# A change to a kernel

A Trainium2 kernel in raw Bass. Each change is traced through the code before it is run; then its result is given, and at the end why.

## The inputs

From the reference program:

~~~python
kernel_name = 'mk_dlrm_tower_d1_rec_r8_291c66'
~~~

The reference program's inputs, by name, type and shape:

~~~text
dense_ctx: float32 [512, 16]
ids: int32 [512, 39]
tbl_0: float32 [12500, 16]
tbl_1: float32 [12500, 16]
tbl_2: float32 [1000, 16]
tbl_3: float32 [1250, 16]
tbl_4: float32 [12500, 16]
tbl_5: float32 [125000, 16]
tbl_6: float32 [1000, 16]
tbl_7: float32 [1250, 16]
tbl_8: float32 [1250, 16]
tbl_9: float32 [1000, 16]
tbl_10: float32 [1250, 16]
tbl_11: float32 [1000, 16]
tbl_12: float32 [12500, 16]
tbl_13: float32 [12500, 16]
tbl_14: float32 [12500, 16]
tbl_15: float32 [1250, 16]
tbl_16: float32 [1000, 16]
tbl_17: float32 [12500, 16]
tbl_18: float32 [1000, 16]
tbl_19: float32 [125000, 16]
tbl_20: float32 [12500, 16]
tbl_21: float32 [1250, 16]
tbl_22: float32 [12500, 16]
tbl_23: float32 [125000, 16]
tbl_24: float32 [125000, 16]
tbl_25: float32 [1250, 16]
tbl_26: float32 [1000, 16]
tbl_27: float32 [1250, 16]
tbl_28: float32 [1000, 16]
tbl_29: float32 [1250, 16]
tbl_30: float32 [125000, 16]
tbl_31: float32 [1250, 16]
tbl_32: float32 [12500, 16]
tbl_33: float32 [125000, 16]
tbl_34: float32 [1000, 16]
tbl_35: float32 [1250, 16]
tbl_36: float32 [125000, 16]
tbl_37: float32 [12500, 16]
tbl_38: float32 [12500, 16]
W_top1: float32 [272, 512]
b_top1: float32 [512]
W_top2: float32 [512, 256]
b_top2: float32 [256]
W_top3: float32 [256, 1]
L0_rec_w0: float32 [39, 39, 128]
L0_rec_w1: float32 [39, 64, 128]
L0_rec_w2: float32 [39, 64, 128]
L0_rec_b0: float32 [128]
L0_rec_b1: float32 [128]
L0_rec_b2: float32 [128]
~~~

## The kernel

This version passes the check below. Parts that the changes do not touch are left out, as marked.

~~~python
from contextlib import ExitStack
import numpy as np
import concourse.bass as bass
from concourse import mybir
P = 128
B = 512
F = 39
D = 16
S = 128
HALF = S // 2
DENSE = 16
H1, H2 = 512, 256
CB = 32
N = CB * D
NCH = B // CB
QUAD = 32
FPT = P // QUAD
GAT = -(-F // FPT)
LAST = (F - FPT * (GAT - 1)) * QUAD
GBUF = 3
BLOCK = P // 16
STEP = 17
COPIES = 7
DELTAS = (F + 1) // 2
DPT = P // F
T0 = -(-DELTAS // DPT)
R0 = DPT * F
R0_LAST = (DPT - (DPT * T0 - DELTAS)) * F
G0 = -(-T0 // 2)
G1 = GAT
RING = 8
HRING = 4
EARLY = 6
LAST_EARLY = 4
RELU0_AFTER = (3, 3, 3)
PIECES = ((0, 3), (3, 6), (6, 10))
SPLIT = {"L0": (1,), "L2": (0, 1, 2, 5, 6, 8), "L1": (1, 2, 3, 5, 6, 7, 9)}
THROUGH_PSUM = (("L2", 2), ("L1", 2), ("L1", 6), ("L2", 6))
BASE_AFTER = ("L2", 9)
FIRST_GATHERS = {("L0", 1): 7, ("L1", 9): 3}
FIRST_CUTS = ((0, 2), (2, 4), (4, T0))
GATHERS_AFTER = {("L0", 0): 2, ("L2", 1): 3, ("L1", 2): 1, ("L1", 4): 1, ("L1", 8): 1, ("L2", 6): 2}
ALU = mybir.AluOpType
ACT = mybir.ActivationFunctionType
AX = mybir.AxisListType
# ... lines 46 to 48 left out
def early_of(i):
    return LAST_EARLY if i == NCH - 1 else EARLY
def stages_of(i):
    out = []
    early = early_of(i)
    if i < NCH:
        out.append((i, "L0", range(G0)))
    if i >= 1:
        out.append((i - 1, "L2", range(early)))
    if i < NCH:
        out.append((i, "L1", range(G1)))
    if i >= 1:
        out.append((i - 1, "L2", range(early, G1)))
    return out
def finish_order(kind, gs):
    out = []
    for g in gs:
        if g not in SPLIT[kind]:
            out.append(g)
        if g - 1 in gs and g - 1 in SPLIT[kind]:
            out.append(g - 1)
    if gs[-1] in SPLIT[kind]:
        out.append(gs[-1])
    return out
STAGES = [x for i in range(NCH + 1) for x in stages_of(i)]
ORDER = [(c, kind, g) for c, kind, gs in STAGES for g in gs]
NUMBER = {x: n + 1 for n, x in enumerate(ORDER)}
DONE = {x: n + 1 for n, x in enumerate((c, kind, g) for c, kind, gs in STAGES for g in finish_order(kind, gs))}
SPLITS = [x for x in ORDER if x[2] in SPLIT[x[1]]]
SPLIT_NUMBER = {x: n + 1 for n, x in enumerate(SPLITS)}
POOL_NUMBER = {x: n + 1 for n, x in enumerate(x for x in SPLITS if x[1:] not in THROUGH_PSUM)}
TILED_NUMBER = {x: n + 1 for n, x in enumerate(x for x in SPLITS if x[1:] in THROUGH_PSUM)}
RINGED = [x for x in ORDER if x not in TILED_NUMBER]
PROD_NUMBER = {x: n + 1 for n, x in enumerate(RINGED)}
def tiled_behind(c, kind, g, places):
    n = NUMBER[c, kind, g] - 1 - places
    return ORDER[n] if n >= 0 and ORDER[n] in TILED_NUMBER else None
def tiles_until(i):
    return sum(1 for j in range(i + 1) for c, kind, gs in stages_of(j) for g in gs if (c, kind, g) in TILED_NUMBER)
def products_of(c, kind, gs):
    whole_ones = [PROD_NUMBER[c, kind, g] for g in gs if (c, kind, g) in PROD_NUMBER]
    tiled = [TILED_NUMBER[c, kind, g] for g in gs if (c, kind, g) in TILED_NUMBER]
    return max(whole_ones, default=0), max(tiled, default=0)
def slot(c, kind, g):
    return (PROD_NUMBER[c, kind, g] - 1) % RING
def split_slot(c, kind, g):
    return (SPLIT_NUMBER[c, kind, g] - 1) % HRING
def shape_of(kind, g):
    if kind == "L0":
        return (R0_LAST, 1) if g == G0 - 1 else (R0, 2)
    return P, 2
def whole(kind):
    return [g for g in range(G1) if g not in SPLIT[kind]]
def gathers_after(i, kind, g):
    return FIRST_GATHERS.get((kind, g), 0) if i == 0 else GATHERS_AFTER.get((kind, g), 0)
def stage_end(c, kind):
    return max(DONE[c, kind, g] for g in range(G0 if kind == "L0" else G1))
def tower_kernel(nc, ids, offsets, table, w0a, w0b, w1, w1_split, w2, w2_split, biases, wt1, bt1, wt2, bt2, wt3, ctxT, out):
    with ExitStack() as ctx:
        def sb(name, shape, dt=F32):
            return ctx.enter_context(nc.sbuf_tensor(name, shape, dt))
        def psum(name, shape, dt=F32):
            return ctx.enter_context(nc.psum_tensor(name, shape, dt))
        def sem(name):
            return ctx.enter_context(nc.semaphore(name))
        ids_sb = sb("ids_sb", [P, NCH, GAT], I32)
        offsets_sb = sb("offsets_sb", [P, GAT], I32)
        index = sb("index", [P, NCH, GAT], I32)
        gat = sb("gat", [P, GBUF, GAT, D])
        x0_dram = nc.dram_tensor("x0_rows", [NCH, COPIES * F, N], F32, kind="Internal")
        x0base = sb("x0base", [R0, N])
        spread0 = sb("spread0", [P, T0, N])
        spread = sb("spread", [P, 2, G1, N])
# ... lines 122 to 124 left out
        high_w = {k: sb(f"high_w_{k}", [P, 2 * len(SPLIT[k]), S], F32R) for k in SPLIT}
        low_w = {k: sb(f"low_w_{k}", [P, 2 * len(SPLIT[k]), S], F32R) for k in SPLIT}
        wide1, wide2 = 2 * len(SPLIT["L1"]) * S, 2 * len(SPLIT["L2"]) * S
        n1, n2 = -(-wide1 // N), -(-wide2 // N)
        w1_part = spread[:, 1, 0:n1, :].rearrange("p g n -> p (g n)")[:, 0:wide1]
        w2_part = spread[:, 1, n1:n1 + n2, :].rearrange("p g n -> p (g n)")[:, 0:wide2]
        bias_sb = sb("bias_sb", [S, 3])
        prod = sb("prod", [P, RING, 2, N])
        w0_mirror = prod[0:R0, 0, :, :].rearrange("p k n -> p (k n)")[:, 0:T0 * S]
        high = sb("high", [P, HRING, 2, N], F32R)
        low = sb("low", [P, HRING, 2, N], F32R)
        r01 = sb("r01", [P, N])
        r2 = sb("r2", [P, N])
        logit01 = sb("logit01", [P, B])
        logit2 = sb("logit2", [P, B])
        ctx_sb = sb("ctx_sb", [DENSE, B])
        wt1_sb = sb("wt1_sb", [P, 2, H1])
        wt1c_sb = sb("wt1c_sb", [DENSE, H1])
        bt1_sb = sb("bt1_sb", [P, H1 // P])
        wt2_sb = sb("wt2_sb", [P, H1 // P, H2])
        bt2_sb = sb("bt2_sb", [P, H2 // P])
        wt3_sb = sb("wt3_sb", [P, H2 // P])
        y_sb = sb("y_sb", [1, B])
        h1 = spread0[:, 0:H1 // P, :]
        h2 = spread0[:, H1 // P:H1 // P + H2 // P, :]
        scratch = psum("scratch", [P, 2, N])
        base = scratch[:, 0, :]
        x1 = psum("x1", [P, 2, N])
        x2 = psum("x2", [P, 2, N])
        z01 = psum("z01", [P, N])
        z2 = psum("z2", [P, N])
        h1_sum = (z01, x1[:, 0, :], x1[:, 1, :], x2[:, 1, :])
        h2_sum = (base, x2[:, 0, :])
        ids_in = sem("ids_in")
# ... lines 159 to 163 left out
        top_in = sem("top_in")
# ... lines 165 to 170 left out
        spread0_in = sem("spread0_in")
        spread_in = [[sem(f"spread_in{p}_{b}") for b in range(2)] for p in range(len(PIECES))]
        w0_folded = sem("w0_folded")
        high_w_ready = sem("high_w_ready")
        low_w_ready = sem("low_w_ready")
        prod_done = sem("prod_done")
        high_ready = sem("high_ready")
        pool_low = sem("pool_low")
        tile_prod = sem("tile_prod")
        tile_high = sem("tile_high")
        tile_low = sem("tile_low")
        mm_done = sem("mm_done")
        x1_ready = sem("x1_ready")
        x2_ready = sem("x2_ready")
        r0_ready = sem("r0_ready")
# ... lines 186 to 198 left out
        def _(sp):
            def store_x0(c):
                sp.wait_ge(gathered[c % GBUF], 16 * GAT * (c // GBUF + 1))
                done = x0_stored[c % 2]
                full = GAT - 1
                for at in (0, F):
                    first = x0_dram[c, at:at + 1, 0:1]
                    sp.dma_start(bass.AP(first.tensor, first.offset, [[D, P], [FPT * N, full], [1, D]]),
                                 gat[:, c % GBUF, 0:full, :]).then_inc(done, 16)
                    tail = x0_dram[c, at + FPT * full:at + FPT * full + 1, 0:1]
                    sp.dma_start(bass.AP(tail.tensor, tail.offset, [[D, LAST], [1, D]]),
                                 gat[0:LAST, c % GBUF, full, :]).then_inc(done, 16)
            def repeat_x0(c):
                sp.wait_ge(x0_stored[c % 2], 64 * (c // 2 + 1))
                row = x0_dram[c, 0:1, 0:1]
                to = x0_dram[c, 2 * F:2 * F + 1, 0:1]
                sp.dma_start(bass.AP(to.tensor, to.offset, [[N, F], [F * N, COPIES - 2], [1, N]]),
                             bass.AP(row.tensor, row.offset, [[N, F], [0, COPIES - 2], [1, N]])
                             ).then_inc(x0_copied[c % 2], 16)
            def load_base(c, js=range(DPT)):
                sp.wait_ge(x0_stored[c % 2], 64 * (c // 2 + 1))
                if c >= 1:
                    sp.wait_ge(base_ready, c)
                for j in js:
                    row = x0_dram[c, (F - j * T0) % F:(F - j * T0) % F + 1, 0:1]
                    sp.dma_start(x0base[j * F:(j + 1) * F, :], bass.AP(row.tensor, row.offset, [[N, F], [1, N]])
                                 ).then_inc(base_in, 16)
            def load_first(at, end, done, js):
                row = x0_dram[0, at:at + 1, 0:1]
                for j in js:
                    sp.dma_start(spread0[j * F:(j + 1) * F, at:end, :].rearrange("p t n -> p (t n)"),
                                 bass.AP(row.tensor, row.offset, [[N, F], [1, (end - at) * N]])).then_inc(done, 16)
            def load_spread0(c):
                sp.wait_ge(prod_done, PROD_NUMBER[c - 1, "L0", G0 - 1])
                sp.wait_ge(x0_copied[c % 2], 16 * (c // 2 + 1))
                row = x0_dram[c, 0:1, 0:1]
                sp.dma_start(spread0[:, :, :].rearrange("p t n -> p (t n)"),
                             bass.AP(row.tensor, row.offset, [[N, P], [1, T0 * N]])).then_inc(spread0_in, 16)
            def load_spread(c, p):
                at, end = PIECES[p]
                sp.wait_ge(x0_copied[c % 2], 16 * (c // 2 + 1))
                if c == 1 and p == 0:
                    sp.wait_ge(low_w_ready, 3)
                if c >= 2:
                    ringed, tiled = products_of(c - 2, "L2", range(at, end))
                    sp.wait_ge(prod_done, ringed)
                    if tiled:
                        sp.wait_ge(tile_prod, tiled)
                row = x0_dram[c, at:at + 1, 0:1]
                src = bass.AP(row.tensor, row.offset, [[STEP * N, P // BLOCK], [0, BLOCK], [1, (end - at) * N]])
                sp.dma_start(spread[:, c % 2, at:end, :].rearrange("p g n -> p (g n)"), src
                             ).then_inc(spread_in[p][c % 2], 16)
# ... lines 251 to 261 left out
            for n, (at, end) in enumerate(FIRST_CUTS):
                load_first(at, end, spread0_first[n], (0, 1))
                if n == 0:
                    repeat_x0(0)
            for p in range(len(PIECES)):
                load_spread(0, p)
            store_x0(1)
            load_base(1)
            repeat_x0(1)
            load_spread0(1)
            for p in range(len(PIECES)):
                load_spread(1, p)
            sp.dma_start(wt1_sb[:, :, :], wt1[0:2 * P, :].rearrange("(t p) n -> p t n", p=P)).then_inc(top_in, 16)
            sp.dma_start(wt1c_sb[:, :], wt1[2 * P:, :]).then_inc(top_in, 16)
            sp.dma_start(bt1_sb[:, :], bt1).then_inc(top_in, 16)
            sp.dma_start(wt2_sb[:, :, :], wt2.rearrange("(t p) n -> p t n", p=P)).then_inc(top_in, 16)
            sp.dma_start(bt2_sb[:, :], bt2).then_inc(top_in, 16)
            sp.dma_start(wt3_sb[:, :], wt3).then_inc(top_in, 16)
            sp.dma_start(ctx_sb[:, :], ctxT).then_inc(top_in, 16)
            store_x0(2)
            for i in range(1, NCH - 1):
                repeat_x0(i + 1)
                load_base(i + 1)
                load_spread0(i + 1)
                for p in range(len(PIECES)):
                    load_spread(i + 1, p)
                if i + 2 < NCH:
                    store_x0(i + 2)
            sp.wait_ge(y_ready, 1)
            sp.dma_start(out.rearrange("b o -> o b"), y_sb[:, :]).then_inc(out_written, 16)
            sp.wait_ge(out_written, 16)
        @block.gpsimd
        def _(pool):
            def gather(c, j):
                if j == 0 and c >= GBUF:
                    old = c - GBUF
                    pool.wait_ge(x0_stored[old % 2], 64 * (old // 2 + 1))
                rows = LAST if j == GAT - 1 else P
                pool.indirect_dma_start(
                    out=gat[0:rows, c % GBUF, j, :], out_offset=None, in_=table,
                    in_offset=bass.IndirectOffsetOnAxis(ap=index[0:rows, c, j:j + 1], axis=0),
                ).then_inc(gathered[c % GBUF], 16)
            def take_low(c, kind, g):
                pool.wait_ge(high_ready, POOL_NUMBER[c, kind, g])
                rows, k = shape_of(kind, g)
                h = split_slot(c, kind, g)
                pool.tensor_tensor(low[0:rows, h, 0:k, :], prod[0:rows, slot(c, kind, g), 0:k, :],
                                   high[0:rows, h, 0:k, :].bitcast(F32), ALU.subtract).then_inc(pool_low, 1)
            pool.wait_ge(ids_in, 32)
            pool.tensor_tensor(index[:, :, :], ids_sb[:, :, :],
                               offsets_sb[:, :].unsqueeze(1).to_broadcast([P, NCH, GAT]), ALU.add
                               ).then_inc(index_ready, 1)
            pool.wait_ge(index_ready, 1)
            for c in range(2):
                for j in range(GAT):
                    gather(c, j)
            for i in range(NCH + 1):
                ahead = [(i + 2, j) for j in range(GAT)] if i + 2 < NCH else []
                for c, kind, gs in stages_of(i):
                    for g in gs:
                        if (c, kind, g) in POOL_NUMBER:
                            take_low(c, kind, g)
                        for _ in range(gathers_after(i, kind, g)):
                            if ahead:
                                gather(*ahead.pop(0))
                assert not ahead
        @block.scalar
        def _(act):
            def split_weights(kind, rows, w):
                act.activation(high_w[kind][0:rows, :, :].rearrange("p t s -> p (t s)"), w, ACT.Copy
                               ).then_inc(high_w_ready, 1)
            def load_first():
                act.wait_ge(x0_stored[0], 64)
                j = DPT - 1
                row = x0_dram[0, F - j * T0:F - j * T0 + 1, 0:1]
                act.dma_start(x0base[j * F:(j + 1) * F, :], bass.AP(row.tensor, row.offset, [[N, F], [1, N]])
                              ).then_inc(base_in, 16)
                for n, (at, end) in enumerate(FIRST_CUTS):
                    row = x0_dram[0, at:at + 1, 0:1]
                    act.dma_start(spread0[j * F:(j + 1) * F, at:end, :].rearrange("p t n -> p (t n)"),
                                  bass.AP(row.tensor, row.offset, [[N, F], [1, (end - at) * N]])
                                  ).then_inc(spread0_first[n], 16)
            def take_base(c):
                act.wait_ge(base_in, 16 * DPT * (c + 1))
                if c >= 1:
                    act.wait_ge(prod_done, PROD_NUMBER[c - 1, "L0", G0 - 1])
                    if tiles_until(c - 1):
                        act.wait_ge(tile_low, tiles_until(c - 1))
                act.activation(base[0:R0, :], x0base[:, :], ACT.Copy).then_inc(base_ready, 1)
            def take_high(c, kind, g):
                n = SPLIT_NUMBER[c, kind, g]
                act.wait_ge(prod_done, PROD_NUMBER[c, kind, g])
                if n > HRING:
                    act.wait_ge(mm_done, DONE[SPLITS[n - 1 - HRING]])
                rows, k = shape_of(kind, g)
                act.activation(high[0:rows, split_slot(c, kind, g), 0:k, :],
                               prod[0:rows, slot(c, kind, g), 0:k, :], ACT.Copy).then_inc(high_ready, 1)
            def take_tiled_high(c, kind, g):
                n = SPLIT_NUMBER[c, kind, g]
                act.wait_ge(tile_prod, TILED_NUMBER[c, kind, g])
                if n > HRING:
                    act.wait_ge(mm_done, DONE[SPLITS[n - 1 - HRING]])
                rows, _ = shape_of(kind, g)
                act.activation(high[0:rows, split_slot(c, kind, g), :, :], scratch[0:rows, :, :], ACT.Copy
                               ).then_inc(tile_high, 1)
            def copies(to, z, layer, tile, ready):
                if tile == 0:
                    parts = [(0, HALF, 0), (HALF, S, 0)]
                else:
                    parts = [(q * QUAD, (q + 1) * QUAD, (q + 1) % 2 * QUAD) for q in range(FPT)]
                for at, end, k in parts:
                    act.activation(to[at:end, tile, :], z[k:k + end - at, :], ACT.Relu,
                                   bias=bias_sb[k:k + end - at, layer:layer + 1]).then_inc(ready, 1)
            def first_copies():
                act.wait_ge(mm_done, stage_end(0, "L0"))
                for tile in range(2):
                    for q in range(tile, FPT, 2):
                        act.activation(x1[q * QUAD:(q + 1) * QUAD, tile, :], z01[0:QUAD, :], ACT.Relu,
                                       bias=bias_sb[0:QUAD, 0:1]).then_inc(x1_ready, 1)
            def relu0(c, part):
                if part == 0:
                    act.wait_ge(mm_done, stage_end(c, "L0"))
                    if c >= 1:
                        ringed, tiled = products_of(c - 1, "L1", range(G1))
                        act.wait_ge(prod_done, ringed)
                        if tiled:
                            act.wait_ge(tile_prod, tiled)
                if part < 2:
                    copies(x1, z01, 0, part, x1_ready)
# ... lines 391 to 395 left out
            def relu1(c, part):
                if part == 0:
                    act.wait_ge(mm_done, stage_end(c, "L1"))
                    if c >= 1:
                        ringed, tiled = products_of(c - 1, "L2", range(G1))
                        act.wait_ge(prod_done, ringed)
                        if tiled:
                            act.wait_ge(tile_prod, tiled)
                if part < 2:
                    copies(x2, z01, 1, part, x2_ready)
# ... lines 406 to 408 left out
            def relu2(c):
                act.wait_ge(mm_done, stage_end(c, "L2"))
                if c >= 1:
                    act.wait_ge(summed2, c)
                act.activation(r2[:, :], z2[:, :], ACT.Relu, bias=bias_sb[:, 2:3]).then_inc(r2_ready, 1)
            act.wait_ge(w0_folded, 1)
            split_weights("L0", R0, w0_sb[:, 2 * SPLIT["L0"][0]:2 * SPLIT["L0"][0] + 2, :].rearrange("p t s -> p (t s)"))
            act.wait_ge(w1_in, 32)
            split_weights("L1", P, w1_part)
            act.wait_ge(w2_in, 32)
            split_weights("L2", P, w2_part)
            act.wait_ge(bias_in, 16)
            load_first()
            take_base(0)
            for i in range(NCH + 1):
                if i >= 2:
                    for part in range(3):
                        relu1(i - 1, part)
                if i == NCH:
                    relu2(NCH - 2)
                for c, kind, gs in stages_of(i):
                    for g in gs:
                        if (c, kind, g) in POOL_NUMBER:
                            take_high(c, kind, g)
                        if (c, kind, g) in TILED_NUMBER:
                            take_tiled_high(c, kind, g)
                        if i == 1 and kind == "L0" and g == 1:
                            for part in range(3):
                                relu1(0, part)
                        if kind == "L0" and g == G0 - 1 and i >= 2:
                            relu2(i - 2)
                        if kind == "L2" and i < NCH:
                            for part in range(3):
                                if g == RELU0_AFTER[part]:
# ... lines 443 to 450 left out
            relu2(NCH - 1)
            act.wait_ge(top_in, 16 * 7)
            for m in range(H1 // P):
                act.wait_ge(h1_done, m + 1)
                act.activation(h1[:, m, :], h1_sum[m][:, :], ACT.Relu,
                               bias=bt1_sb[:, m:m + 1]).then_inc(h1_ready, 1)
            for m in range(H2 // P):
                act.wait_ge(h2_done, m + 1)
                act.activation(h2[:, m, :], h2_sum[m][:, :], ACT.Relu,
                               bias=bt2_sb[:, m:m + 1]).then_inc(h2_ready, 1)
            act.wait_ge(y_done, 1)
            act.activation(y_sb[:, :], z01[0:1, :], ACT.Copy).then_inc(y_ready, 1)
        @block.vector
        def _(dve):
            def free_slot(c, kind, g):
                n = PROD_NUMBER[c, kind, g] - RING
                if n < 1:
                    return
                old = RINGED[n - 1]
                if old in POOL_NUMBER:
                    dve.wait_ge(pool_low, POOL_NUMBER[old])
                else:
                    dve.wait_ge(mm_done, DONE[old])
            def product0(c, g):
                if g == 0:
                    dve.wait_ge(base_ready, c + 1)
                    if c >= 1:
                        dve.wait_ge(spread0_in, 16 * c)
                for n, (at, _) in enumerate(FIRST_CUTS):
                    if c == 0 and 2 * g == at:
                        dve.wait_ge(spread0_first[n], 16 * DPT)
                free_slot(c, "L0", g)
                rows, k = shape_of("L0", g)
                dve.tensor_tensor(prod[0:rows, slot(c, "L0", g), 0:k, :], spread0[0:rows, 2 * g:2 * g + k, :],
                                  base[0:rows, :].unsqueeze(1).to_broadcast([rows, k, N]),
                                  ALU.mult).then_inc(prod_done, 1)
            def wait_factors(c, kind, g):
                ready = x1_ready if kind == "L1" else x2_ready
                if g == 0:
                    dve.wait_ge(ready, (2 + FPT) * (c + 1) + (2 if kind == "L1" else 0))
                for p, (at, _) in enumerate(PIECES):
                    if g == at and kind == "L1":
                        dve.wait_ge(spread_in[p][c % 2], 16 * (c // 2 + 1))
            def product(c, kind, g):
                x = x1 if kind == "L1" else x2
                wait_factors(c, kind, g)
                free_slot(c, kind, g)
                rows, k = shape_of(kind, g)
                dve.tensor_tensor(prod[0:rows, slot(c, kind, g), :, :],
                                  spread[0:rows, c % 2, g, :].unsqueeze(1).to_broadcast([rows, k, N]),
                                  x[0:rows, :, :], ALU.mult).then_inc(prod_done, 1)
            def first_copies():
                dve.wait_ge(bias_in, 16)
                dve.wait_ge(mm_done, stage_end(0, "L0"))
                for tile in range(2):
                    for q in range(1 - tile, FPT, 2):
                        dve.tensor_scalar(x1[q * QUAD:(q + 1) * QUAD, tile, :], z01[QUAD:2 * QUAD, :],
                                          bias_sb[QUAD:2 * QUAD, 0:1], 0.0, ALU.add, ALU.max).then_inc(x1_ready, 1)
            def sum01(c):
                dve.wait_ge(r0_ready, c + 1)
                dve.wait_ge(r1_ready, c + 1)
                dve.tensor_reduce(logit01[:, c * CB:(c + 1) * CB], r01[:, :].rearrange("p (b d) -> p b d", d=D),
                                  AX.X, ALU.add).then_inc(summed01, 1)
            def sum2(c):
                dve.wait_ge(r2_ready, c + 1)
                dve.tensor_reduce(logit2[:, c * CB:(c + 1) * CB], r2[:, :].rearrange("p (b d) -> p b d", d=D),
                                  AX.X, ALU.add).then_inc(summed2, 1)
            def tiled_product(i, c, kind, g):
                x = x1 if kind == "L1" else x2
                wait_factors(c, kind, g)
                if i < NCH:
                    dve.wait_ge(prod_done, PROD_NUMBER[i, "L0", G0 - 1])
                n = TILED_NUMBER[c, kind, g]
                if n >= 2:
                    dve.wait_ge(tile_low, n - 1)
                rows, k = shape_of(kind, g)
                dve.tensor_tensor(scratch[0:rows, :, :],
                                  spread[0:rows, c % 2, g, :].unsqueeze(1).to_broadcast([rows, k, N]),
                                  x[0:rows, :, :], ALU.mult).then_inc(tile_prod, 1)
            def take_tiled_low(c, kind, g):
                dve.wait_ge(tile_high, TILED_NUMBER[c, kind, g])
                rows, _ = shape_of(kind, g)
                h = split_slot(c, kind, g)
                dve.tensor_tensor(low[0:rows, h, :, :], scratch[0:rows, :, :], high[0:rows, h, :, :].bitcast(F32),
                                  ALU.subtract).then_inc(tile_low, 1)
            def split_weights(kind, rows, w, done):
                dve.wait_ge(high_w_ready, done)
                dve.tensor_tensor(low_w[kind][0:rows, :, :].rearrange("p t s -> p (t s)"), w,
                                  high_w[kind][0:rows, :, :].rearrange("p t s -> p (t s)").bitcast(F32),
                                  ALU.subtract).then_inc(low_w_ready, 1)
            dve.wait_ge(w0_in, 32)
            w0_all = w0_sb[:, :, :].rearrange("p t s -> p (t s)")
            dve.tensor_tensor(w0_all, w0_all, w0_mirror, ALU.add).then_inc(w0_folded, 1)
            split_weights("L0", R0, w0_sb[:, 2 * SPLIT["L0"][0]:2 * SPLIT["L0"][0] + 2, :].rearrange("p t s -> p (t s)"), 1)
            split_weights("L1", P, w1_part, 2)
# ... lines 546 to 565 left out
        def _(pe):
            def sum_whole(c, kind, g, closes):
                z, w = {"L0": (z01, w0_sb), "L1": (z01, w1_sb), "L2": (z2, w2_sb)}[kind]
                at = 2 * g if kind == "L0" else 2 * whole(kind).index(g)
                rows, k = shape_of(kind, g)
                pe.wait_ge(prod_done, PROD_NUMBER[c, kind, g])
                for j in range(k):
                    last = pe.matmul(z[:, :], w[0:rows, at + j, :], prod[0:rows, slot(c, kind, g), j, :],
                                     start=g == 0 and j == 0, stop=closes and j == k - 1)
                last.then_inc(mm_done, 1)
            def sum_high(c, kind, g):
                z = {"L0": z01, "L1": z01, "L2": z2}[kind]
                at = 2 * SPLIT[kind].index(g)
                rows, k = shape_of(kind, g)
                h = split_slot(c, kind, g)
                tiled = TILED_NUMBER.get((c, kind, g))
                if not tiled:
                    pe.wait_ge(high_ready, POOL_NUMBER[c, kind, g])
                if tiled:
                    pe.wait_ge(tile_high, tiled)
                for j in range(k):
                    for v in (high_w, low_w):
                        pe.matmul(z[:, :], v[kind][0:rows, at + j, :], high[0:rows, h, j, :],
                                  start=g == 0 and j == 0 and v is high_w, stop=False)
            def sum_low(c, kind, g, closes):
                z = {"L0": z01, "L1": z01, "L2": z2}[kind]
                at = 2 * SPLIT[kind].index(g)
                rows, k = shape_of(kind, g)
                h = split_slot(c, kind, g)
                tiled = TILED_NUMBER.get((c, kind, g))
                if not tiled:
                    pe.wait_ge(pool_low, POOL_NUMBER[c, kind, g])
                if tiled:
                    pe.wait_ge(tile_low, tiled)
                for j in range(k):
                    last = pe.matmul(z[:, :], high_w[kind][0:rows, at + j, :], low[0:rows, h, j, :],
                                     start=False, stop=closes and j == k - 1)
                last.then_inc(mm_done, 1)
            def sum_stage(c, kind, gs):
                closing = stage_end(c, kind)
                if kind == "L0" and c >= 1:
                    pe.wait_ge(r1_ready, c)
                if kind == "L1":
                    pe.wait_ge(r0_ready, c + 1)
                if kind == "L2" and gs[0] == 0 and c >= 1:
                    pe.wait_ge(r2_ready, c)
                for g in gs:
                    if g in SPLIT[kind]:
                        sum_high(c, kind, g)
                    else:
                        sum_whole(c, kind, g, DONE[c, kind, g] == closing)
                    if g - 1 in gs and g - 1 in SPLIT[kind]:
                        sum_low(c, kind, g - 1, DONE[c, kind, g - 1] == closing)
                if gs[-1] in SPLIT[kind]:
                    sum_low(c, kind, gs[-1], DONE[c, kind, gs[-1]] == closing)
            pe.wait_ge(w1_in, 32)
            pe.wait_ge(w2_in, 32)
            pe.wait_ge(low_w_ready, 3)
            for i in range(NCH):
                for c, kind, gs in stages_of(i):
                    sum_stage(c, kind, gs)
            pe.wait_ge(top_in, 16 * 7)
            pe.wait_ge(r0_ready, NCH)
            pe.wait_ge(r1_ready, NCH)
            for m in range(H1 // P - 1):
                pe.matmul(h1_sum[m][:, :], wt1c_sb[:, m * P:(m + 1) * P], ctx_sb[:, :], start=True, stop=False)
            for c, kind, gs in stages_of(NCH):
                sum_stage(c, kind, gs)
            m = H1 // P - 1
            ringed, tiled = products_of(NCH - 1, "L2", range(G1))
            pe.wait_ge(prod_done, ringed)
            if tiled:
                pe.wait_ge(tile_prod, tiled)
            pe.matmul(h1_sum[m][:, :], wt1c_sb[:, m * P:(m + 1) * P], ctx_sb[:, :], start=True, stop=False)
            pe.wait_ge(summed01, NCH)
            for m in range(H1 // P):
                pe.matmul(h1_sum[m][:, :], wt1_sb[:, 0, m * P:(m + 1) * P], logit01[:, :], start=False, stop=False)
            pe.wait_ge(summed2, NCH)
            for m in range(H1 // P):
                pe.matmul(h1_sum[m][:, :], wt1_sb[:, 1, m * P:(m + 1) * P], logit2[:, :],
                          start=False, stop=True).then_inc(h1_done, 1)
            for m in range(H2 // P):
                for k in range(H1 // P):
                    if m == 0:
                        pe.wait_ge(h1_ready, k + 1)
                    last = pe.matmul(h2_sum[m][:, :], wt2_sb[:, k, m * P:(m + 1) * P], h1[:, k, :],
                                     start=(k == 0), stop=(k == H1 // P - 1))
                last.then_inc(h2_done, 1)
            for k in range(H2 // P):
                pe.wait_ge(h2_ready, k + 1)
                last = pe.matmul(z01[0:1, :], wt3_sb[:, k:k + 1], h2[:, k, :],
                                 start=(k == 0), stop=(k == H2 // P - 1))
            last.then_inc(y_done, 1)
def layer_rows(w, gs):
    parts = np.arange(P)
    rows = (STEP * (parts // BLOCK)[:, None] + np.arange(G1)[None, :]) % F
    k = parts % QUAD
    out = np.stack([w.reshape(F, 2, QUAD, S)[rows, ((parts // QUAD + tile) % 2)[:, None], k[:, None]]
                    for tile in range(2)], axis=2)
    out[P - QUAD:, 0] = 0
    return out[:, list(gs)].reshape(P, 2 * len(gs) * S)
def first_rows(w, second, first):
    full = np.zeros((T0 * DPT, F, S), w.dtype)
    full[:DELTAS] = w[first, second]
    full = full.reshape(DPT, T0, F, S).transpose(0, 2, 1, 3)
    return np.stack([np.roll(full[j], j * T0, axis=0) for j in range(DPT)]).reshape(R0, T0 * S)
def kernel(**inputs):
# ... lines 673 to 676 left out
    h_of = np.tile(fields, (DELTAS, 1))
# ... lines 678 to 706 left out
    ap = {k: nc.dram_tensor(k, v.shape, mybir.dt.from_np(v.dtype), kind="ExternalInput").ap()
          for k, v in arrays.items()}
    out = nc.dram_tensor("out_dram", (B, 1), F32, kind="ExternalOutput").ap()
# ... lines 710 to 715 left out
~~~

## The check

Each version is built for the chip and then run in the instruction-level simulator with its race detector on. The run must end, and the outputs must be finite and agree with the reference within bounds. A version can fail by a data race, a semaphore race, a deadlock, NaN or inf, wrong values, a read of memory that it has not written, or a refusal by the build. The simulator fills memory that was never written with NaN and refuses most reads of bytes that still belong to an earlier tile.

## Change 1, to the kernel above

~~~diff
--- before.py
+++ after.py
@@ -28,14 +28,19 @@
 R0_LAST = (DPT - (DPT * T0 - DELTAS)) * F
 G0 = -(-T0 // 2)
 G1 = GAT
-RING = 8
+RING = 9
 HRING = 4
+DRING = 3
 EARLY = 6
 LAST_EARLY = 4
 RELU0_AFTER = (3, 3, 3)
 PIECES = ((0, 3), (3, 6), (6, 10))
-SPLIT = {"L0": (1,), "L2": (0, 1, 2, 5, 6, 8), "L1": (1, 2, 3, 5, 6, 7, 9)}
-THROUGH_PSUM = (("L2", 2), ("L1", 2), ("L1", 6), ("L2", 6))
+SPLIT = {"L0": (1,), "L2": (0, 1, 2, 3, 4, 5, 6, 7), "L1": (0, 1, 2, 3, 5, 6, 7, 8)}
+THROUGH_PSUM = (("L2", 1), ("L2", 4), ("L1", 2), ("L1", 6), ("L2", 7))
+BY_DMA = (("L2", 0), ("L2", 2), ("L1", 0), ("L1", 3), ("L1", 8))
+ADD_PLACES = 1
+DMA_PLACES = 5
+OVER = 2
 BASE_AFTER = ("L2", 9)
 FIRST_GATHERS = {("L0", 1): 7, ("L1", 9): 3}
 FIRST_CUTS = ((0, 2), (2, 4), (4, T0))
@@ -60,26 +65,27 @@
     if i >= 1:
         out.append((i - 1, "L2", range(early, G1)))
     return out
-def finish_order(kind, gs):
-    out = []
-    for g in gs:
-        if g not in SPLIT[kind]:
-            out.append(g)
-        if g - 1 in gs and g - 1 in SPLIT[kind]:
-            out.append(g - 1)
-    if gs[-1] in SPLIT[kind]:
-        out.append(gs[-1])
-    return out
 STAGES = [x for i in range(NCH + 1) for x in stages_of(i)]
 ORDER = [(c, kind, g) for c, kind, gs in STAGES for g in gs]
 NUMBER = {x: n + 1 for n, x in enumerate(ORDER)}
-DONE = {x: n + 1 for n, x in enumerate((c, kind, g) for c, kind, gs in STAGES for g in finish_order(kind, gs))}
 SPLITS = [x for x in ORDER if x[2] in SPLIT[x[1]]]
+LOWS = [x for x in SPLITS if x[1:] not in BY_DMA]
+LOW_NUMBER = {x: n + 1 for n, x in enumerate(LOWS)}
 SPLIT_NUMBER = {x: n + 1 for n, x in enumerate(SPLITS)}
-POOL_NUMBER = {x: n + 1 for n, x in enumerate(x for x in SPLITS if x[1:] not in THROUGH_PSUM)}
+WHOLE_NUMBER = {x: n + 1 for n, x in enumerate(x for x in SPLITS if x[1:] not in THROUGH_PSUM)}
+POOL_NUMBER = {x: n + 1 for n, x in enumerate(x for x in LOWS if x[1:] not in THROUGH_PSUM)}
+ADDED = [x for x in ORDER if x[1:] in BY_DMA]
+ADD_NUMBER = {x: n + 1 for n, x in enumerate(ADDED)}
 TILED_NUMBER = {x: n + 1 for n, x in enumerate(x for x in SPLITS if x[1:] in THROUGH_PSUM)}
 RINGED = [x for x in ORDER if x not in TILED_NUMBER]
 PROD_NUMBER = {x: n + 1 for n, x in enumerate(RINGED)}
+def place_of_low(c, kind, g):
+    last = NUMBER[c, kind, (G0 if kind == "L0" else G1) - 1] + (OVER if kind == "L1" and c >= 1 else 0)
+    return ORDER[min(NUMBER[c, kind, g] + (DMA_PLACES if (kind, g) in BY_DMA else 1), last) - 1]
+LOWS_BEHIND = {x: [y for y in ORDER if y[2] in SPLIT[y[1]] and place_of_low(*y) == x] for x in ORDER}
+ADDS_BEHIND = {x: [y for y in ADDED if NUMBER[y] + ADD_PLACES == NUMBER[x]] for x in ORDER}
+FINISH = [y for x in ORDER for y in ([x] if x[2] not in SPLIT[x[1]] else []) + LOWS_BEHIND[x]]
+DONE = {x: n + 1 for n, x in enumerate(FINISH)}
 def tiled_behind(c, kind, g, places):
     n = NUMBER[c, kind, g] - 1 - places
     return ORDER[n] if n >= 0 and ORDER[n] in TILED_NUMBER else None
@@ -93,6 +99,10 @@
     return (PROD_NUMBER[c, kind, g] - 1) % RING
 def split_slot(c, kind, g):
     return (SPLIT_NUMBER[c, kind, g] - 1) % HRING
+def low_slot(c, kind, g):
+    return (LOW_NUMBER[c, kind, g] - 1) % HRING
+def add_slot(c, kind, g):
+    return (ADD_NUMBER[c, kind, g] - 1) % DRING
 def shape_of(kind, g):
     if kind == "L0":
         return (R0_LAST, 1) if g == G0 - 1 else (R0, 2)
@@ -133,20 +143,21 @@
         w0_mirror = prod[0:R0, 0, :, :].rearrange("p k n -> p (k n)")[:, 0:T0 * S]
         high = sb("high", [P, HRING, 2, N], F32R)
         low = sb("low", [P, HRING, 2, N], F32R)
+        added = sb("added", [P, DRING, 2, N], F32R)
         r01 = sb("r01", [P, N])
         r2 = sb("r2", [P, N])
         logit01 = sb("logit01", [P, B])
         logit2 = sb("logit2", [P, B])
-        ctx_sb = sb("ctx_sb", [DENSE, B])
-        wt1_sb = sb("wt1_sb", [P, 2, H1])
-        wt1c_sb = sb("wt1c_sb", [DENSE, H1])
         bt1_sb = sb("bt1_sb", [P, H1 // P])
-        wt2_sb = sb("wt2_sb", [P, H1 // P, H2])
         bt2_sb = sb("bt2_sb", [P, H2 // P])
         wt3_sb = sb("wt3_sb", [P, H2 // P])
         y_sb = sb("y_sb", [1, B])
-        h1 = spread0[:, 0:H1 // P, :]
-        h2 = spread0[:, H1 // P:H1 // P + H2 // P, :]
+        wt1_sb = spread0[:, 0:2, :]
+        wt1c_sb = spread0[0:DENSE, 2, :]
+        ctx_sb = spread0[0:DENSE, 3, :]
+        wt2_sb = spread0[:, 4:6, :].rearrange("p a (b n) -> p (a b) n", n=H2)
+        h1 = spread[:, 0, 0:H1 // P, :]
+        h2 = spread[:, 0, H1 // P:H1 // P + H2 // P, :]
         scratch = psum("scratch", [P, 2, N])
         base = scratch[:, 0, :]
         x1 = psum("x1", [P, 2, N])
@@ -176,6 +187,9 @@
         prod_done = sem("prod_done")
         high_ready = sem("high_ready")
         pool_low = sem("pool_low")
+        neg_ready = sem("neg_ready")
+        high_summed = sem("high_summed")
+        low_added = [sem(f"low_added_{k}_{g}") for k, g in BY_DMA]
         tile_prod = sem("tile_prod")
         tile_high = sem("tile_high")
         tile_low = sem("tile_low")
@@ -271,13 +285,6 @@
             load_spread0(1)
             for p in range(len(PIECES)):
                 load_spread(1, p)
-            sp.dma_start(wt1_sb[:, :, :], wt1[0:2 * P, :].rearrange("(t p) n -> p t n", p=P)).then_inc(top_in, 16)
-            sp.dma_start(wt1c_sb[:, :], wt1[2 * P:, :]).then_inc(top_in, 16)
-            sp.dma_start(bt1_sb[:, :], bt1).then_inc(top_in, 16)
-            sp.dma_start(wt2_sb[:, :, :], wt2.rearrange("(t p) n -> p t n", p=P)).then_inc(top_in, 16)
-            sp.dma_start(bt2_sb[:, :], bt2).then_inc(top_in, 16)
-            sp.dma_start(wt3_sb[:, :], wt3).then_inc(top_in, 16)
-            sp.dma_start(ctx_sb[:, :], ctxT).then_inc(top_in, 16)
             store_x0(2)
             for i in range(1, NCH - 1):
                 repeat_x0(i + 1)
@@ -287,6 +294,14 @@
                     load_spread(i + 1, p)
                 if i + 2 < NCH:
                     store_x0(i + 2)
+            sp.wait_ge(prod_done, PROD_NUMBER[NCH - 1, "L0", G0 - 1])
+            sp.dma_start(wt1_sb, wt1[0:2 * P, :].rearrange("(t p) n -> p t n", p=P)).then_inc(top_in, 16)
+            sp.dma_start(wt1c_sb, wt1[2 * P:, :]).then_inc(top_in, 16)
+            sp.dma_start(bt1_sb[:, :], bt1).then_inc(top_in, 16)
+            sp.dma_start(wt2_sb, wt2.rearrange("(t p) n -> p t n", p=P)).then_inc(top_in, 16)
+            sp.dma_start(bt2_sb[:, :], bt2).then_inc(top_in, 16)
+            sp.dma_start(wt3_sb[:, :], wt3).then_inc(top_in, 16)
+            sp.dma_start(ctx_sb, ctxT).then_inc(top_in, 16)
             sp.wait_ge(y_ready, 1)
             sp.dma_start(out.rearrange("b o -> o b"), y_sb[:, :]).then_inc(out_written, 16)
             sp.wait_ge(out_written, 16)
@@ -302,11 +317,19 @@
                     in_offset=bass.IndirectOffsetOnAxis(ap=index[0:rows, c, j:j + 1], axis=0),
                 ).then_inc(gathered[c % GBUF], 16)
             def take_low(c, kind, g):
-                pool.wait_ge(high_ready, POOL_NUMBER[c, kind, g])
+                pool.wait_ge(high_ready, WHOLE_NUMBER[c, kind, g])
+                if LOW_NUMBER[c, kind, g] > HRING:
+                    pool.wait_ge(mm_done, DONE[LOWS[LOW_NUMBER[c, kind, g] - 1 - HRING]])
                 rows, k = shape_of(kind, g)
                 h = split_slot(c, kind, g)
-                pool.tensor_tensor(low[0:rows, h, 0:k, :], prod[0:rows, slot(c, kind, g), 0:k, :],
+                pool.tensor_tensor(low[0:rows, low_slot(c, kind, g), 0:k, :], prod[0:rows, slot(c, kind, g), 0:k, :],
                                    high[0:rows, h, 0:k, :].bitcast(F32), ALU.subtract).then_inc(pool_low, 1)
+            def add_low(c, kind, g):
+                pool.wait_ge(neg_ready, ADD_NUMBER[c, kind, g])
+                rows, k = shape_of(kind, g)
+                pool.dma_start(added[0:rows, add_slot(c, kind, g), 0:k, :].rearrange("p k n -> p (k n)"),
+                               prod[0:rows, slot(c, kind, g), 0:k, :].rearrange("p k n -> p (k n)"), accum_op=ALU.add
+                               ).then_inc(low_added[BY_DMA.index((kind, g))], 16)
             pool.wait_ge(ids_in, 32)
             pool.tensor_tensor(index[:, :, :], ids_sb[:, :, :],
                                offsets_sb[:, :].unsqueeze(1).to_broadcast([P, NCH, GAT]), ALU.add
@@ -321,6 +344,8 @@
                     for g in gs:
                         if (c, kind, g) in POOL_NUMBER:
                             take_low(c, kind, g)
+                        for x in ADDS_BEHIND[c, kind, g]:
+                            add_low(*x)
                         for _ in range(gathers_after(i, kind, g)):
                             if ahead:
                                 gather(*ahead.pop(0))
@@ -348,19 +373,30 @@
                     if tiles_until(c - 1):
                         act.wait_ge(tile_low, tiles_until(c - 1))
                 act.activation(base[0:R0, :], x0base[:, :], ACT.Copy).then_inc(base_ready, 1)
+            def free_high(c, kind, g):
+                n = SPLIT_NUMBER[c, kind, g] - HRING
+                if n >= 1:
+                    old = SPLITS[n - 1]
+                    if old in ADD_NUMBER:
+                        act.wait_ge(high_summed, ADD_NUMBER[old])
+                    else:
+                        act.wait_ge(mm_done, DONE[old])
             def take_high(c, kind, g):
-                n = SPLIT_NUMBER[c, kind, g]
                 act.wait_ge(prod_done, PROD_NUMBER[c, kind, g])
-                if n > HRING:
-                    act.wait_ge(mm_done, DONE[SPLITS[n - 1 - HRING]])
+                free_high(c, kind, g)
                 rows, k = shape_of(kind, g)
                 act.activation(high[0:rows, split_slot(c, kind, g), 0:k, :],
                                prod[0:rows, slot(c, kind, g), 0:k, :], ACT.Copy).then_inc(high_ready, 1)
+            def take_neg_high(c, kind, g):
+                n = ADD_NUMBER[c, kind, g]
+                if n > DRING:
+                    act.wait_ge(mm_done, DONE[ADDED[n - 1 - DRING]])
+                rows, k = shape_of(kind, g)
+                act.activation(added[0:rows, add_slot(c, kind, g), 0:k, :],
+                               prod[0:rows, slot(c, kind, g), 0:k, :], ACT.Copy, scale=-1.0).then_inc(neg_ready, 1)
             def take_tiled_high(c, kind, g):
-                n = SPLIT_NUMBER[c, kind, g]
                 act.wait_ge(tile_prod, TILED_NUMBER[c, kind, g])
-                if n > HRING:
-                    act.wait_ge(mm_done, DONE[SPLITS[n - 1 - HRING]])
+                free_high(c, kind, g)
                 rows, _ = shape_of(kind, g)
                 act.activation(high[0:rows, split_slot(c, kind, g), :, :], scratch[0:rows, :, :], ACT.Copy
                                ).then_inc(tile_high, 1)
@@ -428,8 +464,10 @@
                     relu2(NCH - 2)
                 for c, kind, gs in stages_of(i):
                     for g in gs:
-                        if (c, kind, g) in POOL_NUMBER:
+                        if (c, kind, g) in WHOLE_NUMBER:
                             take_high(c, kind, g)
+                        if (c, kind, g) in ADD_NUMBER:
+                            take_neg_high(c, kind, g)
                         if (c, kind, g) in TILED_NUMBER:
                             take_tiled_high(c, kind, g)
                         if i == 1 and kind == "L0" and g == 1:
@@ -469,6 +507,8 @@
                 old = RINGED[n - 1]
                 if old in POOL_NUMBER:
                     dve.wait_ge(pool_low, POOL_NUMBER[old])
+                elif old in ADD_NUMBER:
+                    dve.wait_ge(low_added[BY_DMA.index(old[1:])], 16 * (old[0] + 1))
                 else:
                     dve.wait_ge(mm_done, DONE[old])
             def product0(c, g):
@@ -529,9 +569,11 @@
                                   x[0:rows, :, :], ALU.mult).then_inc(tile_prod, 1)
             def take_tiled_low(c, kind, g):
                 dve.wait_ge(tile_high, TILED_NUMBER[c, kind, g])
+                if LOW_NUMBER[c, kind, g] > HRING:
+                    dve.wait_ge(mm_done, DONE[LOWS[LOW_NUMBER[c, kind, g] - 1 - HRING]])
                 rows, _ = shape_of(kind, g)
                 h = split_slot(c, kind, g)
-                dve.tensor_tensor(low[0:rows, h, :, :], scratch[0:rows, :, :], high[0:rows, h, :, :].bitcast(F32),
+                dve.tensor_tensor(low[0:rows, low_slot(c, kind, g), :, :], scratch[0:rows, :, :], high[0:rows, h, :, :].bitcast(F32),
                                   ALU.subtract).then_inc(tile_low, 1)
             def split_weights(kind, rows, w, done):
                 dve.wait_ge(high_w_ready, done)
@@ -577,32 +619,34 @@
                 z = {"L0": z01, "L1": z01, "L2": z2}[kind]
                 at = 2 * SPLIT[kind].index(g)
                 rows, k = shape_of(kind, g)
-                h = split_slot(c, kind, g)
-                tiled = TILED_NUMBER.get((c, kind, g))
-                if not tiled:
-                    pe.wait_ge(high_ready, POOL_NUMBER[c, kind, g])
-                if tiled:
-                    pe.wait_ge(tile_high, tiled)
+                if (c, kind, g) in TILED_NUMBER:
+                    pe.wait_ge(tile_high, TILED_NUMBER[c, kind, g])
+                else:
+                    pe.wait_ge(high_ready, WHOLE_NUMBER[c, kind, g])
                 for j in range(k):
                     for v in (high_w, low_w):
-                        pe.matmul(z[:, :], v[kind][0:rows, at + j, :], high[0:rows, h, j, :],
-                                  start=g == 0 and j == 0 and v is high_w, stop=False)
+                        last = pe.matmul(z[:, :], v[kind][0:rows, at + j, :], high[0:rows, split_slot(c, kind, g), j, :],
+                                         start=g == 0 and j == 0 and v is high_w, stop=False)
+                if (c, kind, g) in ADD_NUMBER:
+                    last.then_inc(high_summed, 1)
             def sum_low(c, kind, g, closes):
                 z = {"L0": z01, "L1": z01, "L2": z2}[kind]
                 at = 2 * SPLIT[kind].index(g)
                 rows, k = shape_of(kind, g)
-                h = split_slot(c, kind, g)
-                tiled = TILED_NUMBER.get((c, kind, g))
-                if not tiled:
-                    pe.wait_ge(pool_low, POOL_NUMBER[c, kind, g])
-                if tiled:
-                    pe.wait_ge(tile_low, tiled)
+                if (c, kind, g) in ADD_NUMBER:
+                    pe.wait_ge(low_added[BY_DMA.index((kind, g))], 16 * (c + 1))
+                    of = added[0:rows, add_slot(c, kind, g), :, :]
+                else:
+                    if (c, kind, g) in TILED_NUMBER:
+                        pe.wait_ge(tile_low, TILED_NUMBER[c, kind, g])
+                    else:
+                        pe.wait_ge(pool_low, POOL_NUMBER[c, kind, g])
+                    of = low[0:rows, low_slot(c, kind, g), :, :]
                 for j in range(k):
-                    last = pe.matmul(z[:, :], high_w[kind][0:rows, at + j, :], low[0:rows, h, j, :],
+                    last = pe.matmul(z[:, :], high_w[kind][0:rows, at + j, :], of[:, j, :],
                                      start=False, stop=closes and j == k - 1)
                 last.then_inc(mm_done, 1)
             def sum_stage(c, kind, gs):
-                closing = stage_end(c, kind)
                 if kind == "L0" and c >= 1:
                     pe.wait_ge(r1_ready, c)
                 if kind == "L1":
@@ -613,11 +657,9 @@
                     if g in SPLIT[kind]:
                         sum_high(c, kind, g)
                     else:
-                        sum_whole(c, kind, g, DONE[c, kind, g] == closing)
-                    if g - 1 in gs and g - 1 in SPLIT[kind]:
-                        sum_low(c, kind, g - 1, DONE[c, kind, g - 1] == closing)
-                if gs[-1] in SPLIT[kind]:
-                    sum_low(c, kind, gs[-1], DONE[c, kind, gs[-1]] == closing)
+                        sum_whole(c, kind, g, DONE[c, kind, g] == stage_end(c, kind))
+                    for x in LOWS_BEHIND[c, kind, g]:
+                        sum_low(*x, DONE[x] == stage_end(*x[:2]))
             pe.wait_ge(w1_in, 32)
             pe.wait_ge(w2_in, 32)
             pe.wait_ge(low_w_ready, 3)
@@ -628,7 +670,7 @@
             pe.wait_ge(r0_ready, NCH)
             pe.wait_ge(r1_ready, NCH)
             for m in range(H1 // P - 1):
-                pe.matmul(h1_sum[m][:, :], wt1c_sb[:, m * P:(m + 1) * P], ctx_sb[:, :], start=True, stop=False)
+                pe.matmul(h1_sum[m][:, :], wt1c_sb[:, m * P:(m + 1) * P], ctx_sb, start=True, stop=False)
             for c, kind, gs in stages_of(NCH):
                 sum_stage(c, kind, gs)
             m = H1 // P - 1
@@ -636,7 +678,7 @@
             pe.wait_ge(prod_done, ringed)
             if tiled:
                 pe.wait_ge(tile_prod, tiled)
-            pe.matmul(h1_sum[m][:, :], wt1c_sb[:, m * P:(m + 1) * P], ctx_sb[:, :], start=True, stop=False)
+            pe.matmul(h1_sum[m][:, :], wt1c_sb[:, m * P:(m + 1) * P], ctx_sb, start=True, stop=False)
             pe.wait_ge(summed01, NCH)
             for m in range(H1 // P):
                 pe.matmul(h1_sum[m][:, :], wt1_sb[:, 0, m * P:(m + 1) * P], logit01[:, :], start=False, stop=False)
~~~

### Trace

1. Hunks in order.
- Constants: `RING` 9, `DRING` 3, new `SPLIT`, `THROUGH_PSUM`, `BY_DMA`, places.
- Order tables: `finish_order` goes; `LOWS`, `WHOLE_NUMBER`, `ADDED`, `LOWS_BEHIND`, `ADDS_BEHIND`, `FINISH` come.
- `low_slot`, `add_slot`; SBUF `added` in F32R.
- Top weights move into `spread0`; `h1`, `h2` move into `spread[:, 0]`.
- Semaphores `neg_ready`, `high_summed`, five `low_added`.
- SP: top loads move behind the chunk loop, after a `prod_done` wait.
- Pool: `take_low` uses new numbers and gains an `mm_done` wait; `add_low` is an accumulating DMA.
- ACT: `free_high`, `take_neg_high`.
- DVE: `free_slot` waits `low_added`; `take_tiled_low` gains a wait and a slot.
- PE: `sum_high` increments `high_summed`; `sum_low` picks a source; lows follow `LOWS_BEHIND`; `ctx_sb` loses its slice.

2. Numbers: NCH=16, GAT=G1=10, DELTAS=20, DPT=3, T0=7, G0=4, R0=117. A middle trip i runs L0(i) 0..3, L2(i-1) 0..5, L1(i) 0..9, L2(i-1) 6..9. Trip 15 cuts L2 at 4. Trip 16 runs L2(15) 0..9.

3. Where do the DMA lows land? In a middle trip (L2,0) lands behind L2,5; (L2,2) behind L1,1; (L1,0) behind L1,5; (L1,3) behind L1,8. (L1,8) is limited to two places past L1,9, thus L2,7. For c=0 the limit is L1,9, and PE runs `sum_whole` before the low there. In trip 15 it lands behind L2(14),5; in trip 16 (L2,2) lands behind L2(15),7. Every low stays before the stage that restarts its accumulator: L0(c+1) waits `r1_ready`, and L2(c) with `gs[0] == 0` waits `r2_ready`.

4. Does `DONE` agree with PE order? `FINISH` lists a whole group first, then `LOWS_BEHIND`, as `sum_stage` does. `stage_end` remains the maximum, so L1 closes on (L1,8), and `relu1` waits for that count. L1,0 is split now, as L2,0 already was; `start=g==0 and j==0 and v is high_w` starts them once, on the first matmul.

5. Added slots. ADDED runs L1(0) 0,3,8; L2(0) 0,2; L1(1) 0,3,8; and so on. n=4, L2(0),0, reuses slot 0 after `DONE[ADDED[0]]`, L1(0),0, finished behind L1(0),5. n=7, L1(1),3, waits for L2(0),0, finished behind L2(0),5. In trip 15, L1(15),3 waits for L2(14),0, behind L1(15),1. All awaited items lie earlier, and the PE read preceding `mm_done` itself waited for the DMA. Slot reuse is closed.

6. The accumulating DMA. ACT writes `added` = -round(prod) and increments `neg_ready`; Pool executes `pool.wait_ge(neg_ready, ADD_NUMBER...)` before `accum_op=ALU.add`. The Trainium skill (DMA page) warns that an accumulate reads its destination and writes later with nothing held in between. No other write of that slot is open: the ACT write is complete and the next waits for PE's low. Accumulate and a cast to float32r are both allowed on the GpSimd queue by that page. It does not say whether the two combine in one transfer; that remains builder behaviour. The result is prod minus its rounded high, the same quantity as the subtraction before.

7. Can `low_added` be met by the wrong increment? There is one semaphore per (kind, g), so one increment of 16 per chunk. The next chunk's add needs `neg_ready` for n+5, which needs `DONE[ADDED]` of n+2, after PE passed its wait for n. DVE's wait comes nine ringed products later; a middle chunk has 19 (24 less 5), so DVE passes it before producing the next chunk's operand. Ordered.

8. Prod slots. `free_slot` now has three branches: `pool_low`, `low_added`, `mm_done`. For a DMA group, ACT `take_high` and `take_neg_high` and the DMA all read prod. The negation is later in ACT's strict FIFO, and the DMA follows it. `low_added` at 16*(c+1) covers all three.

9. High and low rings. A DMA group's high is read only by PE's high matmuls, and `high_summed` sits on the last. Other groups wait for `DONE[old]`, after the low reader. Is `low_slot` shared across Pool and DVE safely? Both writers wait for `DONE[LOWS[... - 1 - HRING]]`. `high_ready` counts ACT's `WHOLE_NUMBER` order; Pool and PE use the same number. Pool's lows skip DMA groups consistently through `POOL_NUMBER`.

10. Is there a wait cycle? Pool at position p waits for highs at p and lows four back. A low y is finished behind y+1, and DMA lows before it in FINISH come from x no later than about y-4, whose adds were issued at x+1. The clipped (L1(0),8) is added at L1,9 on Pool, and PE uses it there. ACT at L0(1),1 (split 10) waits for split 6, L1(0),5, earlier than that. No backward edge appears.

11. Tiled groups. Their distances are now 3 at least (L2,1 to L2,4; L2,4 to L2,7 in trips 15 and 16). `tiled_product` waits `tile_low` n-1, so DVE must have issued the previous low by then. Its loop is in lines 546 to 565, left out; how far `tiled_behind` delays is unseen, and so is the take_base call site. `take_base` still waits for every tile low before writing scratch bank 0.

12. Top-tower aliases. SP waits `PROD_NUMBER[15, L0, 3]`, the last read of `spread0`, before filling it. Shapes: wt1 [128,2,512], wt1c [16,512], ctx [16,512], wt2 [128,4,256] from slices 4:6. PE and ACT wait for `top_in` 112, and PE reaches that wait only after trip 15, so it holds up no L0 product. `h1`, `h2` use spread parity 0, slices 0:6, last held by chunk 14; ACT writes them after `h1_done`, behind PE's wait for all L2(15) products, which follow chunk 14's on DVE.

13. Startup staging: wide1 = wide2 = 2048, so n1 = n2 = 4 and 8 of 10 spread slices are used. `load_spread(1, 0)` waits `low_w_ready` 3. The mirror's 896 columns fit prod slot 0. The host arrays are prepared in the partly hidden `kernel`; nothing is guessed there.

14. Space growth: prod +4096, added +12288, split weights +6144, whole weights about -3072, top tensors -12288, about 7 KiB net. The printed tensors total about 191 KiB, under the roughly 208 KiB usable.

15. Operand legality: `added` is SBUF for ACT, DMA and PE; Pool touches no PSUM. `scale=-1.0` is an immediate the activation takes. `of[:, j, :]` covers 117 or 128 rows matching the weights.

16. Forecast: no fault follows from the printed lines. The riskiest new access is the accumulate into `added` and the PE read of it, closed by `neg_ready` before and `pe.wait_ge(low_added[...], 16 * (c + 1))` after. Remaining doubt lies in the accumulate with a float32r destination and the unseen DVE loop. A pass is expected.

Verdict before the run: it passes the check (chance of passing: 73 in 100).

### Result

The version passed the check.

## Why change 1 passed

A near version deadlocked:

~~~text
DeadlockException: Deadlock detected!
simulate(): machine quiescent with 44 timeline(s) still parked — deadlock:
  core 0 I-1351: parked on SemWait { wait: SyncWait { sync_type: semaphore, id: 130, ant_name: Some("high_ready"), wait_mode: sem_ge_imm, wait_value: Some(105), wait_reg: None }, receive_overhead_ns: 35 }
  core 0 I-2581: parked on SemWait { wait: SyncWait { sync_type: semaphore, id: 144, ant_name: Some("mm_done"), wait_mode: sem_ge_imm, wait_value: Some(357), wait_reg: None }, receive_overhead_ns: 8 }
[cut]
~~~

From that version to this one (the hunks that bear on the fault; 11 others are left out):

~~~diff
--- before.py
+++ after.py
@@ -31,5 +31,5 @@
 RING = 9
 HRING = 4
-DRING = 2
+DRING = 3
 EARLY = 6
 LAST_EARLY = 4
@@ -69,7 +69,10 @@
 ORDER = [(c, kind, g) for c, kind, gs in STAGES for g in gs]
 NUMBER = {x: n + 1 for n, x in enumerate(ORDER)}
-SPLITS = [x for x in ORDER if x[2] in SPLIT[x[1]] and x[1:] not in BY_DMA]
+SPLITS = [x for x in ORDER if x[2] in SPLIT[x[1]]]
+LOWS = [x for x in SPLITS if x[1:] not in BY_DMA]
+LOW_NUMBER = {x: n + 1 for n, x in enumerate(LOWS)}
 SPLIT_NUMBER = {x: n + 1 for n, x in enumerate(SPLITS)}
-POOL_NUMBER = {x: n + 1 for n, x in enumerate(x for x in SPLITS if x[1:] not in THROUGH_PSUM)}
+WHOLE_NUMBER = {x: n + 1 for n, x in enumerate(x for x in SPLITS if x[1:] not in THROUGH_PSUM)}
+POOL_NUMBER = {x: n + 1 for n, x in enumerate(x for x in LOWS if x[1:] not in THROUGH_PSUM)}
 ADDED = [x for x in ORDER if x[1:] in BY_DMA]
 ADD_NUMBER = {x: n + 1 for n, x in enumerate(ADDED)}
@@ -316,11 +318,13 @@
                 ).then_inc(gathered[c % GBUF], 16)
             def take_low(c, kind, g):
-                pool.wait_ge(high_ready, POOL_NUMBER[c, kind, g])
+                pool.wait_ge(high_ready, WHOLE_NUMBER[c, kind, g])
+                if LOW_NUMBER[c, kind, g] > HRING:
+                    pool.wait_ge(mm_done, DONE[LOWS[LOW_NUMBER[c, kind, g] - 1 - HRING]])
                 rows, k = shape_of(kind, g)
                 h = split_slot(c, kind, g)
-                pool.tensor_tensor(low[0:rows, h, 0:k, :], prod[0:rows, slot(c, kind, g), 0:k, :],
+                pool.tensor_tensor(low[0:rows, low_slot(c, kind, g), 0:k, :], prod[0:rows, slot(c, kind, g), 0:k, :],
                                    high[0:rows, h, 0:k, :].bitcast(F32), ALU.subtract).then_inc(pool_low, 1)
             def add_low(c, kind, g):
-                pool.wait_ge(high_summed, ADD_NUMBER[c, kind, g])
+                pool.wait_ge(neg_ready, ADD_NUMBER[c, kind, g])
                 rows, k = shape_of(kind, g)
                 pool.dma_start(added[0:rows, add_slot(c, kind, g), 0:k, :].rearrange("p k n -> p (k n)"),
@@ -380,5 +390,4 @@
             def take_neg_high(c, kind, g):
                 n = ADD_NUMBER[c, kind, g]
-                act.wait_ge(prod_done, PROD_NUMBER[c, kind, g])
                 if n > DRING:
                     act.wait_ge(mm_done, DONE[ADDED[n - 1 - DRING]])
@@ -622,16 +620,11 @@
                 at = 2 * SPLIT[kind].index(g)
                 rows, k = shape_of(kind, g)
-                if (c, kind, g) in ADD_NUMBER:
-                    pe.wait_ge(neg_ready, ADD_NUMBER[c, kind, g])
-                    of = added[0:rows, add_slot(c, kind, g), :, :]
+                if (c, kind, g) in TILED_NUMBER:
+                    pe.wait_ge(tile_high, TILED_NUMBER[c, kind, g])
                 else:
-                    if (c, kind, g) in TILED_NUMBER:
-                        pe.wait_ge(tile_high, TILED_NUMBER[c, kind, g])
-                    else:
-                        pe.wait_ge(high_ready, POOL_NUMBER[c, kind, g])
-                    of = high[0:rows, split_slot(c, kind, g), :, :]
+                    pe.wait_ge(high_ready, WHOLE_NUMBER[c, kind, g])
                 for j in range(k):
                     for v in (high_w, low_w):
-                        last = pe.matmul(z[:, :], v[kind][0:rows, at + j, :], of[:, j, :],
+                        last = pe.matmul(z[:, :], v[kind][0:rows, at + j, :], high[0:rows, split_slot(c, kind, g), j, :],
                                          start=g == 0 and j == 0 and v is high_w, stop=False)
                 if (c, kind, g) in ADD_NUMBER:
~~~

The easiest place to break is the wait `DONE[ADDED[n - 1 - DRING]]` in `take_neg_high` in trip 15, where `LAST_EARLY = 4` moves the L1 groups two places earlier, in front of the deferred low. There (L2(14),0), with `DMA_PLACES = 5`, is finished behind L1(15),1.

In the near version `DRING = 2` makes L1(15),0 wait for that low. Recounted, `DONE[L2(14),0]` is 350+4+3 = 357, the printed `mm_done` value. `high_ready` 105 is its `POOL_NUMBER` for L1(15),1: 102 before trip 15, then L0,1, L2(14),3 and L1(15),1. The waiters are likely ACT at 357 and Pool at 105; the message names no engine. ACT cannot take the high of L1(15),1 until a low that PE sums behind it is done. In that version PE's `sum_high` for L1(15),0 also needed `neg_ready`.

With `DRING = 3`, L1(15),0 waits for L1(14),8, finished behind L2(13),7. L1(15),3 waits for L2(14),0, behind L1(15),1, and L1(15),8 for L2(14),2, behind L1(15),3. All lie earlier. The other edits alone, at `DRING` 2, would still leave the cycle (not run). The rule is from the code: an engine must not wait for an increment that depends on its own later instruction.

On a chip. No chip run of this version is shown, and a pass in the simulator leaves that open.

The trace in hindsight. The forecast was right. Step 5 decided it: it ran the slots with distance three and placed L2(14),0 "behind L1(15),1". It did not write out L1(15),0, the group that would block at distance two; its closing sentence covers it, since L1(14),8 finishes in trip 14. Two details are off, without effect on the forecast. Step 10's bound of about y-4 misses (L1(c),8) for c of 1 or more: `OVER` clips it to three places, so its low comes before that of L2(c-1),6 (in trip 15, L2(14),4), two places behind it; its add, at L1,9, is still earlier. Step 14's 191 KiB is not the printed tensors alone: those total about 183 KiB, and the rest matches the whole-weight tensors in the left-out lines. The recount agrees with 19 ringed products per middle trip, split 10 waiting for split 6, and 7 KiB of net growth. The result settles, for the build and simulator only, step 6's doubt about accumulating into a float32r destination, and shows the unseen DVE loop of step 11 consistent with the rest. Step 11 rested on left-out lines, and steps 13 and 14 partly did.

To carry over. When a buffer ring is reused after a deferred consumer, check its depth against the deferral also in a trip that cuts its stages differently, where the awaited finish may move behind the very group that waits.
